# Graph attention, a spline-basis layer and three normalised graph-convolution layers

A Trainium2 kernel in raw Bass, and a series of changes to it. Each change is traced through the code, then its result is given.

The kernel counts edges into a dense node-by-node matrix with one-hot matmuls, turns it into attention weights, and gathers node features into `AGG` in `NG` = 3 column groups of 418 nodes. A second loop over the groups runs 18 units per group: the scalar, vector and pool engines build spline and `Silu` values in two-half buffers `kv`, `ka`, `kb`, `kc` and `kd`, split them into high and low halves in the six-slot ring `BHL`, and the tensor engine accumulates them in PSUM. The result is normalised and passed through three graph-convolution layers with batch statistics, and the last layer adds back `XR`, reloaded from DRAM over the bytes of `XH`. Engines run independently and are ordered by counting semaphores; some, such as `k_low`, `k_used` and `y_low`, are seeded by vector memsets with the number of free buffers. Many buffers share bytes in zones `Z1` to `Z4`, so a wait often protects an earlier reader of the same bytes.

## The inputs

The reference program's inputs, by name, type and shape:

~~~text
x: float32 [1250, 512]
src: int32 [20000]
dst: int32 [20000]
L0_gnn_W: float32 [512, 512]
L0_gnn_a: float32 [1024, 1]
L0_gnn_base_w: float32 [512, 512]
L0_gnn_spline_w: float32 [512, 512, 8]
L1_gnn_W: float32 [3, 512, 512]
L1_gnn_b: float32 [3, 512]
L1_gnn_gamma: float32 [3, 512]
L1_gnn_beta: float32 [3, 512]
~~~

## The kernel

This version passes the check below. Parts that the changes do not touch are left out, as marked.

~~~python
from contextlib import ExitStack
import concourse.bass as bass
from concourse import mybir
F32 = mybir.dt.float32
F32R = mybir.dt.float32r
F16 = mybir.dt.float16
I32 = mybir.dt.int32
ALU = mybir.AluOpType
ACT = mybir.ActivationFunctionType
AX = mybir.AxisListType.X
P = 128
N = 1250
D = 512
E = 20000
LAYERS = 3
NT = -(-N // P)
NP = NT * P
DC = D // P
NG = 3
G = 418
NGP = NG * G
TAIL = N - (NT - 1) * P
LASTG = N - (NG - 1) * G
HALF = NP // 2
HB = HALF // 2
SUB = P // 2
STEPS = NP // SUB
WIN = 10
CHUNKS = 160
WINDOWS = CHUNKS // WIN
EP = CHUNKS * P
NO_NODE = 4096
ROWS = 125
ROWLEN = E // ROWS
SPL = 8
KB = SPL + 1
BLK = DC * D
INV_STEP = 2.5
LEAK = 0.2
EPS = 1e-5
PAIR = 2
UNITS = KB * DC // PAIR
SUNITS = SPL * DC // PAIR
RING = 6
YB = 4
def build(nc, x, xT, src_c, dst_c, dst_flat, W, a, wk, gwT, gvec, outT):
    x1_dram = nc.dram_tensor("x1_scratch", (D, N), F32, kind="Internal").ap()
    with ExitStack() as ctx:
        def sem(name):
            return ctx.enter_context(nc.semaphore(name))
        base = 16512
        used = {}
        def at(name, col, shape, dt):
            size = 1
            for s in shape:
                size *= s
            size = size * (2 if dt == F16 else 4)
            used[name] = (col, col + -(-size // 4))
            return nc.alloc_sbuf_tensor_at(name, [P, *shape], dt, offset=base + 4 * col)
        Z1, Z2, Z3, Z4, Z5 = 0, 12800, 31232, 36352, 50432
        CT = at("CT", Z1, [NT, NP], F16)
# ... lines 62 to 64 left out
        XT = at("XT", Z1, [DC, NGP], F32)
        CF = at("CF", Z1, [NT, NP], F32R)
        WKf = at("WKf", Z2, [KB, BLK], F32)
        WKh = at("WKh", Z2, [KB, 2, BLK], F16)
        XH = at("XH", Z2, [DC, NP], F32R)
        XL = at("XL", Z2 + 5120, [DC, NP], F32R)
        GWf = at("GWf", Z2 + 10240, [DC, D], F32)
        GWH = at("GWH", Z2 + 12288, [DC, D], F32R)
        GWL = at("GWL", Z2 + 14336, [DC, D], F32R)
        C9 = at("C9", Z2 + 16384, [NP], F16)
        XR = at("XR", Z2, [DC, NGP], F32)
        hx = at("hx", Z3, [NT, D], F32)
        EX = at("EX", Z3, [2, 2, NP], F32)
        AGG = at("AGG", Z3, [DC, NGP], F32)
        Z = at("Z", Z3, [DC, NGP], F32)
        hH = at("hH", Z4, [NT, D], F16)
        hL = at("hL", Z4 + 2560, [NT, D], F16)
        OS = at("OS", Z4 + 5120, [2, WIN, HALF], F16)
        AL = at("AL", Z4 + 5120, [NT, NP], F16)
        U = at("U", Z4 + 5120, [NP], F32)
        SCR = at("SCR", Z4 + 6400, [NP], F32)
        MSK = at("MSK", Z4 + 7680, [2, NP], F16)
        DG = at("DG", Z4 + 8960, [2, NT, P], F32)
        OD = at("OD", Z4 + 11520, [2, WIN, P], F16)
        WAB = at("WAB", Z4 + 12800, [2, D], F32)
        PQ = at("PQ", Z4 + 11520, [2, NP], F32)
        WS = at("WS", Z4 + 11520, [BLK], F32)
        UC = PAIR * G
        kv, ka, kb, kc, kd = (at(f"k{n}", Z4 + i * 2 * UC, [2, UC], F32) for i, n in enumerate("vabcd"))
        BHL = at("BHL", Z4 + 10 * UC, [RING, 2, PAIR, G], F16)
        sq2 = at("sq2", Z4, [2, DC, G], F32)
        rst = at("rst", Z4 + 2 * DC * G, [2, G], F32)
        YH = at("YH", Z4, [NT, D], F32R)
        YL = at("YL", Z4 + 5120, [NT, D], F32R)
        ZT = at("ZT", Z4 + 10240, [2, NGP], F32)
        z5 = [Z5]
        def small(name, shape, dt=F32):
            h = at(name, z5[0], shape, dt)
            z5[0] = -(-used[name][1] // 8) * 8
            return h
# ... lines 105 to 142 left out
        JC = at("JC", Z4 + 5120, [STEPS, CHUNKS], F32)
        JW = at("JW", Z4 + 2560, [2 * DC, D], F16)
        JH = at("JH", Z4 + 5120, [2 * NT, D], F16)
        dsti2 = at("dsti2", Z4, [CHUNKS], I32)
        rowd = at("rowd", Z4 + 160, [ROWLEN], F32)
        DVD = at("DVD", Z4 + 5120, [NT, P], F32)
        tot = at("tot", Z4 + 320, [4, STEPS + 2], F32)
        bns = at("bns", Z4 + 13992, [NT, 6], F32)
        RDN = at("RDN", Z4 + 13568, [G], F32)
        bank = ctx.enter_context(nc.psum_tensor("bank", [P, 8, 512], F32))
# ... lines 153 to 158 left out
        att_in = sem("att_in")
        wk_in = sem("wk_in")
        xT_in = sem("xT_in")
        gw_in = sem("gw_in")
# ... lines 163 to 185 left out
        wa_spread = sem("wa_spread")
        wa_set = sem("wa_set")
        ln_rows = sem("ln_rows")
        h_rows = sem("h_rows")
# ... lines 190 to 201 left out
        agg_unit = sem("agg_unit")
        agg_out = sem("agg_out")
        rden_set = sem("rden_set")
        xpad_set = sem("xpad_set")
# ... lines 206 to 211 left out
        k_abs = sem("k_abs")
        k_clip = sem("k_clip")
        k_sq = sem("k_sq")
        k_cubea = sem("k_cubea")
# ... lines 216 to 218 left out
        k_high = sem("k_high")
        k_low = sem("k_low")
        k_used = sem("k_used")
        kan_copied = sem("kan_copied")
# ... lines 223 to 242 left out
        relu_set = sem("relu_set")
        xr_in = sem("xr_in")
        out_set = sem("out_set")
        stored = sem("stored")
        block = ctx.enter_context(nc.Block())
        @block.sync
        def _(sp):
            sp.dma_start(dsti[:, :], dst_c).then_inc(edges_in, 16)
            sp.dma_start(srci[:, :], src_c).then_inc(edges_in, 16)
            sp.dma_start(rowi[0:ROWS, :], bass.AP(dst_flat.tensor, 0, [[ROWLEN, ROWS], [1, ROWLEN + 1]])
                         ).then_inc(edges_in, 16)
            sp.dma_start(Wat[:, :, :], W.rearrange("(c p) o -> p c o", p=P)).then_inc(att_in, 16)
            sp.dma_start(abc[:, :, :].rearrange("p a b -> p (a b)"), bass.AP(a.tensor, 0, [[0, P], [1, 2 * D]])
                         ).then_inc(att_in, 16)
            sp.wait_ge(pads_set, 1)
            sp.dma_start(hx[:, 0:NT - 1, :], x[0:(NT - 1) * P, :].rearrange("(t p) d -> p t d", p=P)).then_inc(x_in, 16)
            sp.dma_start(hx[0:TAIL, NT - 1, :], x[(NT - 1) * P:N, :]).then_inc(x_in, 16)
            for i in range(KB):
                if i >= 1:
                    sp.wait_ge(wk_in, 16 * i)
                sp.dma_start(WKf[:, i, :].rearrange("p (c o) -> p c o", c=DC),
                             wk[i * D:(i + 1) * D, :].rearrange("(c p) o -> p c o", p=P)).then_inc(wk_in, 16)
            sp.dma_start(gpar[:, :, :, :], gvec).then_inc(gpar_in, 16)
            sp.wait_ge(agg_unit, (DC + 1) * NG)
            sp.dma_start(XT[:, :, 0:N], xT.rearrange("(c p) n -> p c n", p=P)).then_inc(xT_in, 16)
            sp.wait_ge(kan_copied, NG + 1)
            sp.dma_start(x1_dram.rearrange("(c p) n -> p c n", p=P), XT[:, :, 0:N]).then_inc(x1_out, 16)
            for l in range(LAYERS):
                if l > 0:
                    sp.wait_ge(gw_low, l)
                else:
                    sp.wait_ge(k_used, NG * UNITS + RING)
                sp.dma_start(GWf[:, :, :], gwT[l].rearrange("(c p) o -> p c o", p=P)).then_inc(gw_in, 16)
            sp.wait_ge(y_done, LAYERS * NT)
            sp.wait_ge(x1_out, 16)
            sp.dma_start(XR[:, :, 0:N], x1_dram.rearrange("(c p) n -> p c n", p=P)).then_inc(xr_in, 16)
            for c in range(DC):
                sp.wait_ge(out_set, c + 1)
                sp.dma_start(outT[c * P:(c + 1) * P, :], Z[:, c, 0:N]).then_inc(stored, 16)
            sp.wait_ge(stored, 16 * DC)
        @block.gpsimd
        def _(pool):
            nc.gpsimd.memset(hx[:, NT - 1, :], 0.0).then_inc(pads_set, 1)
            nc.gpsimd.iota(iota[:, :], pattern=[[1, HALF]], base=0, channel_multiplier=0,
                           allow_small_or_imprecise_dtypes=True).then_inc(consts_set, 1)
            nc.gpsimd.memset(ident[:, :], 0.0)
            pool.drain()
            nc.gpsimd.affine_select(out=ident[:, :], in_=ident[:, :], compare_op=ALU.not_equal, fill=1.0, base=0,
                                    pattern=[[-1, P]], channel_multiplier=1)
            pool.drain()
            nc.gpsimd.tensor_copy(ident16[:, :], ident[:, :]).then_inc(consts_set, 1)
            for t in range(NT):
                pool.wait_ge(h_high, t + 1)
                nc.gpsimd.tensor_tensor(hL[:, t, :], hx[:, t, :], hH[:, t, :], ALU.subtract).then_inc(h_low, 1)
            for j in range(NT):
                pool.wait_ge(att_high, j + 1)
                nc.gpsimd.tensor_tensor(AL[:, j, :], EX[:, j % 2, 0, :], CT[:, j, :], ALU.subtract).then_inc(att_low, 1)
            for i in range(KB):
                pool.wait_ge(wk_high, i + 1)
                nc.gpsimd.tensor_tensor(WKh[:, i, 1, :], WS[:, :], WKh[:, i, 0, :], ALU.subtract).then_inc(wk_low, 1)
            pool.wait_ge(agg_unit, (DC + 1) * NG)
            nc.gpsimd.memset(XT[:, :, N:NGP], 0.0).then_inc(xpad_set, 1)
            with pool.Fori(0, NG) as g:
                for u in range(SUNITS):
                    pool.wait_ge(k_sq, g * SUNITS + (u + 1))
                    nc.gpsimd.tensor_tensor(kd[:, u % 2, :], kd[:, u % 2, :], kb[:, u % 2, :], ALU.mult
                                            ).then_inc(k_cubeb, 1)
            pool.wait_ge(k_used, NG * UNITS + RING)
            nc.gpsimd.memset(XH[:, :, NGP:NP].bitcast(F32), 0.0).then_inc(xpads_zero, 1)
            nc.gpsimd.memset(XL[:, :, NGP:NP].bitcast(F32), 0.0).then_inc(xpads_zero, 1)
            def split_weights(l):
                nc.gpsimd.tensor_copy(GWH[:, :, :], GWf[:, :, :]).then_inc(gw_high, 1)
                pool.wait_ge(gw_high, l + 1)
                nc.gpsimd.tensor_tensor(GWL[:, :, :], GWf[:, :, :], GWH[:, :, :].bitcast(F32), ALU.subtract
                                        ).then_inc(gw_low, 1)
            pool.wait_ge(gw_in, 16)
            split_weights(0)
            nc.gpsimd.tensor_copy(C9[:, :], C16[:, NT - 1, :]).then_inc(c9_set, 1)
            pool.wait_ge(c9_set, 1)
            pool.wait_ge(x1_out, 16)
            pool.wait_ge(ln_dev, NG)
            for t in range(NT):
                if t >= NT // 2:
                    pool.wait_ge(cf_copied, t)
                src = C9[:, :] if t == NT - 1 else C16[:, t, :]
                nc.gpsimd.tensor_copy(CF[:, t, :], src).then_inc(cf_copied, 1)
            for t in range(NT):
                pool.wait_ge(cf_copied, t + 1)
                d = CF[:, t, t * P:(t + 1) * P]
                nc.gpsimd.tensor_tensor(d, d.bitcast(F32), ident[:, :], ALU.add).then_inc(cf_set, 1)
            for l in range(1, LAYERS):
                pool.wait_ge(gw_in, 16 * (l + 1))
                pool.wait_ge(y_done, NT * l)
                split_weights(l)
        @block.scalar
        def _(act):
            act.wait_ge(wa_spread, 1)
            nc.scalar.copy(WAB[:, :, :], bank[:, 4:6, :]).then_inc(wa_set, 1)
            def copy_sub(t, half, n):
                act.wait_ge(sub_counted, n + 2)
                for s in range(2):
                    src = bank[s * SUB:(s + 1) * SUB, 2 * half:2 * half + 2, 0:HB]
                    dst = CT[half * SUB:(half + 1) * SUB, bass.ds(t, 1), s * HALF:(s + 1) * HALF]
                    ins = nc.scalar.copy(dst.rearrange("p a (b c) -> p (a b) c", b=2), src)
                ins.then_inc(sub_copied, 1)
            with act.Fori(0, KB) as t:
                for half in range(2):
                    copy_sub(t, half, 2 * t + (half + 1))
                act.drain()
                act.wait_ge(wk_in, 16 * t + 16)
                act.wait_ge(wa_set, 1)
                nc.scalar.activation(bank[:, 4:8, :].rearrange("p b c -> p (b c)"),
                                     WKf[:, bass.ds(t, 1), :].rearrange("p a b -> p (a b)"), ACT.Square,
                                     accum_out=wss[:, bass.ds(t, 1)]).then_inc(squares, 1)
            for half in range(2):
                copy_sub(NT - 1, half, 2 * (NT - 1) + half + 1)
            for t in range(NT):
                for b in range(2):
                    act.wait_ge(tposed, 2 * t + b + 1)
                    nc.scalar.copy(C16[:, 5 * b:5 * b + 5, t * P:(t + 1) * P],
                                   bank16[:, 2 * (t % 2) + b, 0:5 * P].rearrange("p (s c) -> p s c", s=5)
                                   ).then_inc(tposed_out, 1)
                if t == 4:
                    act.wait_ge(ln_rowvar, 1)
                    nc.scalar.activation(lnr[:, 0, :], lnr[:, 0, :], ACT.Sqrt).then_inc(ln_rowstd, 1)
            act.wait_ge(ln_rows, 1)
            for t in range(NT):
                nc.scalar.activation(hx[:, t, :], hx[:, t, :], ACT.Relu, bias=lnr[:, 1, t:t + 1],
                                     scale=lnr[:, 0, t:t + 1]).then_inc(h_rows, 1)
            for t in range(NT):
                act.wait_ge(h_rows, t + 1)
                nc.scalar.copy(hH[:, t, :], hx[:, t, :]).then_inc(h_high, 1)
            act.wait_ge(degs_done, 1)
            nc.scalar.activation(dvc[:, :], bank[:, 0, 0:NT], ACT.Sqrt, bias=1.0).then_inc(degs_out, 1)
            act.wait_ge(sumsq_done, 1)
            nc.scalar.activation(wsc[:, 2:3], bank[:, 7, 0:1], ACT.Sqrt, bias=tiny[:, 0:1]).then_inc(norm_set, 1)
            act.wait_ge(pq_spread, 1)
            nc.scalar.copy(PQ[:, 0, :], bank[:, 0:3, :].rearrange("p b c -> p (b c)")[:, 0:NP])
            nc.scalar.copy(PQ[:, 1, :], bank[:, 3:6, :].rearrange("p b c -> p (b c)")[:, 0:NP]).then_inc(pq_set, 1)
            act.wait_ge(pq_set, 1)
            act.wait_ge(h_low, NT)
            def exponentials(j):
                if j >= 2:
                    act.wait_ge(att_low, j - 1)
                for k in range(2):
                    ins = nc.scalar.activation(EX[:, j % 2, k, :], PQ[:, k, :], ACT.Exp, bias=mx[:, 4 + k, j:j + 1])
                ins.then_inc(exps, 1)
            exponentials(0)
            for j in range(NT):
                if j + 1 < NT:
                    exponentials(j + 1)
                act.wait_ge(att_f32, j + 1)
                nc.scalar.copy(CT[:, j, :], EX[:, j % 2, 0, :]).then_inc(att_high, 1)
            act.wait_ge(wscale_set, 1)
            for i in range(KB):
                if i > 0:
                    act.wait_ge(wk_low, i)
                nc.scalar.mul(WS[:, :], WKf[:, i, :], wsc[:, 0:1]).then_inc(wk_scaled, 1)
                act.wait_ge(wk_scaled, i + 1)
                nc.scalar.copy(WKh[:, i, 0, :], WS[:, :]).then_inc(wk_high, 1)
            act.wait_ge(agg_out, NG * DC)
            with act.Fori(0, NG) as g:
                def distance(u):
                    act.wait_ge(agg_out, NG * DC)
                    src = AGG[:, PAIR * (u % 2):PAIR * (u % 2) + PAIR, bass.ds(g * G, G)]
                    nc.scalar.activation(kv[:, u % 2, :].rearrange("p (c n) -> p c n", c=PAIR), src, ACT.Abs,
                                         bias=cen[:, u // 2:u // 2 + 1], scale=INV_STEP).then_inc(k_abs, 1)
                def high(u):
                    act.wait_ge(k_used, g * UNITS + (u + 1))
                    nc.scalar.copy(BHL[:, u % RING, 0, :, :], kc[:, u % 2, :].rearrange("p (c n) -> p c n", c=PAIR)
                                   ).then_inc(k_high, 1)
                distance(0)
                for u in range(SUNITS):
                    if u + 1 < SUNITS:
                        distance(u + 1)
                    act.wait_ge(k_clip, g * SUNITS + (u + 1))
                    act.wait_ge(k_low, g * UNITS + (u + 1))
                    nc.scalar.activation(kc[:, u % 2, :], ka[:, u % 2, :], ACT.Square, scale=(1.0 / 6.0) ** 0.5)
                    nc.scalar.activation(kd[:, u % 2, :], kb[:, u % 2, :], ACT.Square, scale=(4.0 / 6.0) ** 0.5
                                         ).then_inc(k_sq, 1)
                    if u >= 1:
                        act.wait_ge(k_val, g * SUNITS + u)
                        high(u - 1)
                act.wait_ge(k_low, g * UNITS + (SUNITS + 1))
                act.wait_ge(k_val, g * SUNITS + SUNITS)
                high(SUNITS - 1)
                for u in range(SUNITS, UNITS):
                    src = AGG[:, PAIR * (u % 2):PAIR * (u % 2) + PAIR, bass.ds(g * G, G)]
                    nc.scalar.activation(kc[:, u % 2, :].rearrange("p (c n) -> p c n", c=PAIR), src, ACT.Silu
                                         ).then_inc(k_silu, 1)
                    act.wait_ge(k_silu, g * (UNITS - SUNITS) + (u - SUNITS + 1))
                    if u + 1 < UNITS:
                        act.wait_ge(k_low, g * UNITS + (u + 2))
                    high(u)
            def deviation(g):
                act.wait_ge(ln_var, g + 1)
                if g >= 2:
                    act.wait_ge(ln_y, g - 1)
                nc.scalar.activation(rst[:, g % 2, :], bank[:, 6 + g % 2, 0:G], ACT.Sqrt, bias=tiny[:, 1:2],
                                     scale=1.0 / D).then_inc(ln_std, 1)
            def high_part(g):
                act.wait_ge(ln_y, g + 1)
                nc.scalar.activation(XH[:, :, g * G:(g + 1) * G], AGG[:, :, g * G:(g + 1) * G], ACT.Relu
                                     ).then_inc(x_high, 1)
            for g in range(NG):
                act.wait_ge(ln_dev, g + 1)
                if g >= 2:
                    act.wait_ge(ln_var, g - 1)
                nc.scalar.activation(sq2[:, g % 2, :, :], AGG[:, :, g * G:(g + 1) * G], ACT.Square).then_inc(ln_sqr, 1)
                if g >= 1:
                    deviation(g - 1)
                    high_part(g - 1)
            deviation(NG - 1)
            high_part(NG - 1)
            def layer(l, last):
                for t in range(NT):
                    act.wait_ge(y_done, l * NT + (t + 1))
                    nc.scalar.mul(YH[:, t, :], bank[:, t % YB, :], dvc[:, t:t + 1]).then_inc(y_high, 1)
                for c in range(DC):
                    act.wait_ge(bn_var, l * DC + (c + 1))
                    nc.scalar.activation(bnc[:, 2, c:c + 1], bnm[:, 1:2], ACT.Sqrt, bias=tiny[:, 1:2]).then_inc(bn_std, 1)
                    act.wait_ge(bn_set, l * DC + (c + 1))
                    nc.scalar.activation(Z[:, c, :], Z[:, c, :], ACT.Relu, bias=bnc[:, 1, c:c + 1],
                                         scale=bnc[:, 0, c:c + 1]).then_inc(relu_set, 1)
                    if not last:
                        act.wait_ge(relu_set, l * DC + (c + 1))
                        nc.scalar.copy(XH[:, c, 0:NGP], Z[:, c, :]).then_inc(x_high, 1)
            with act.Fori(0, LAYERS - 1) as l:
                layer(l, False)
            layer(LAYERS - 1, True)
        @block.vector
        def _(dve):
            V = nc.vector
            def each(ap, n):
                return bass.AP(ap.tensor, ap.offset, [ap.ap[0], [0, n], ap.ap[1]])
            def wide(ap, m):
                return bass.AP(ap.tensor, ap.offset, [ap.ap[0], ap.ap[1], [0, m]])
            def diagonals(out, cols, done):
                n = out.shape[1]
                V.tensor_tensor(out, each(ident[:, :], n), wide(cols, P), ALU.mult).then_inc(done, 1)
            V.memset(ones[:, :], 1.0)
            V.memset(ones16[:, :], 1.0)
            V.memset(zero16[:, :], 0.0)
            V.memset(cnt[:, :], 0.0)
            V.memset(koff[:, :], 0.0)
            for p in range(SPL):
                V.memset(cen[:, p:p + 1], 0.5 * SPL - 0.5 - p)
            V.memset(tiny[:, 0:1], 1e-30)
            V.memset(tiny[:, 1:2], EPS)
            dve.drain()
            V.memset(wsc[:, :], 0.0).then_inc(consts2_set, 1)
            for i, (free, n) in enumerate(((sub_counted, 2), (g_onehots_used, 2), (sub_copied, 2), (k_used, RING),
                                           (k_low, 2), (kan_copied, 1), (y_low, YB), (z_out, YB))):
                V.memset(junk[:, i:i + 1], 0.0).then_inc(free, n)
            dve.wait_ge(edges_in, 48)
# ... lines 498 to 546 left out
            def window(first, half, buf, ready):
                V.tensor_scalar(kwin[:, buf, :], key[:, bass.ds(first, WIN)], koff[:, 0:1], None, ALU.subtract)
                V.tensor_copy(swin[:, buf, :], srcm[:, bass.ds(first, WIN)])
                dve.drain()
                for k in range(WIN):
                    V.tensor_scalar(OD[:, buf, k, :], iota[:, 0:P], kwin[:, buf, k:k + 1], None, ALU.is_equal)
                    ins = V.tensor_scalar(OS[:, buf, k, :], iota[:, :], swin[:, buf, k:k + 1], None, ALU.is_equal)
                    if k % (WIN // 2) == WIN // 2 - 1:
                        ins.then_inc(ready, 1)
            def next_step():
                V.tensor_scalar(koff[:, 0:1], koff[:, 0:1], float(P), None, ALU.add)
                dve.drain()
# ... lines 559 to 588 left out
            V.scalar_tensor_tensor(lnr[:, 1, :], mv[:, :, 0], -1.0, lnr[:, 0, :], ALU.mult, ALU.mult).then_inc(ln_rows, 1)
            dve.wait_ge(wa_set, 1)
            for t in range(NT):
                dve.wait_ge(h_rows, t + 1)
# ... lines 593 to 640 left out
            for g in range(NG):
# ... lines 642 to 648 left out
                for c in range(DC):
                    dve.wait_ge(agg_unit, u + 2 + c)
                    V.tensor_tensor(AGG[:, c, g * G:(g + 1) * G], bank[:, (u + 1 + c) % 8, 0:G], RDN[:, :], ALU.mult
                                    ).then_inc(agg_out, 1)
            V.reciprocal(dvc[:, :], dvc[:, :])
            dve.drain()
# ... lines 655 to 658 left out
            with dve.Fori(0, NG) as g:
                def low(u):
                    dve.wait_ge(k_high, g * UNITS + (u + 1))
                    V.tensor_tensor(BHL[:, u % RING, 1, :, :].rearrange("p c n -> p (c n)"), kc[:, u % 2, :],
                                    BHL[:, u % RING, 0, :, :].rearrange("p c n -> p (c n)"), ALU.subtract).then_inc(k_low, 1)
                for u in range(SUNITS + 1):
                    if u >= 2:
                        low(u - 2)
                    if u >= 1:
                        v = (u - 1) % 2
                        dve.wait_ge(k_sq, g * SUNITS + u)
                        V.tensor_tensor(kc[:, v, :], kc[:, v, :], ka[:, v, :], ALU.mult).then_inc(k_cubea, 1)
                    if u < SUNITS:
                        dve.wait_ge(k_abs, g * SUNITS + (u + 1))
                        V.tensor_scalar(ka[:, u % 2, :], kv[:, u % 2, :], 2.0, 2.0, ALU.min, ALU.subtract)
                        V.tensor_scalar(kb[:, u % 2, :], kv[:, u % 2, :], 1.0, 1.0, ALU.min, ALU.subtract
                                        ).then_inc(k_clip, 1)
                    if u >= 1:
                        dve.wait_ge(k_cubea, g * SUNITS + u)
                        dve.wait_ge(k_cubeb, g * SUNITS + u)
                        V.tensor_tensor(kc[:, v, :], kd[:, v, :], kc[:, v, :], ALU.subtract).then_inc(k_val, 1)
                for u in range(SUNITS - 1, UNITS):
                    low(u)
                dve.wait_ge(k_used, g * UNITS + (UNITS + RING))
                dve.wait_ge(xT_in, 16)
                dve.wait_ge(xpad_set, 1)
                for c in range(DC):
                    xc = XT[:, c, bass.ds(g * G, G)]
                    ins = V.scalar_tensor_tensor(xc, bank[:, c, 0:G], wsc[:, 1:2], xc, ALU.mult, ALU.add)
                ins.then_inc(kan_copied, 1)
            def centered(g):
                dve.wait_ge(ln_sum, g + 1)
                for c in range(DC):
                    ins = V.scalar_tensor_tensor(AGG[:, c, g * G:(g + 1) * G], bank[:, 4 + g % 2, 0:G], -1.0 / D,
                                                 XT[:, c, g * G:(g + 1) * G], ALU.mult, ALU.add)
                ins.then_inc(ln_dev, 1)
            def normalized(g):
                dve.wait_ge(ln_std, g + 1)
                V.reciprocal(rst[:, g % 2, :], rst[:, g % 2, :])
                dve.drain()
                for c in range(DC):
                    y = AGG[:, c, g * G:(g + 1) * G]
                    ins = V.tensor_tensor(y, y, rst[:, g % 2, :], ALU.mult)
                ins.then_inc(ln_y, 1)
            def split_low(g):
                dve.wait_ge(x_high, g + 1)
                y = slice(g * G, (g + 1) * G)
                V.scalar_tensor_tensor(XL[:, :, y], AGG[:, :, y], 0.0, XH[:, :, y].bitcast(F32), ALU.max, ALU.subtract
                                       ).then_inc(x_low, 1)
            centered(0)
            for g in range(NG):
                if g + 1 < NG:
                    centered(g + 1)
                normalized(g)
                if g >= 1:
                    split_low(g - 1)
            split_low(NG - 1)
            dve.wait_ge(gpar_in, 16)
            def finish(l, c, last):
                if last:
                    dve.wait_ge(xr_in, 16)
                    dve.wait_ge(relu_set, l * DC + (c + 1))
                    V.tensor_tensor(Z[:, c, 0:N], Z[:, c, 0:N], XR[:, c, 0:N], ALU.add).then_inc(out_set, 1)
                else:
                    dve.wait_ge(x_high, l * DC + (NG + c + 1))
                    V.tensor_tensor(XL[:, c, 0:NGP], Z[:, c, :], XH[:, c, 0:NGP].bitcast(F32), ALU.subtract
                                    ).then_inc(x_low, 1)
            def layer(l, last):
                for t in range(NT):
                    dve.wait_ge(y_high, l * NT + (t + 1))
                    V.scalar_tensor_tensor(YL[:, t, :], bank[:, t % YB, :], dvc[:, t:t + 1], YH[:, t, :].bitcast(F32),
                                           ALU.mult, ALU.subtract).then_inc(y_low, 1)
                for c in range(DC):
                    for g in range(NG):
                        u = c * NG + g
                        dve.wait_ge(z_done, l * (DC * NG) + (u + 1))
                        V.tensor_tensor(Z[:, c, g * G:(g + 1) * G], bank[:, YB + u % YB, 0:G],
                                        dvb[:, g * G:(g + 1) * G], ALU.mult).then_inc(z_out, 1)
                    dve.drain()
                    for g in range(NG):
                        V.bn_stats(bnz[:, g, :], Z[:, c, g * G:min((g + 1) * G, N)])
                    dve.drain()
                    V.bn_aggr(bnm[:, :], bnz[:, :, :]).then_inc(bn_var, 1)
                    if c >= 1:
                        finish(l, c - 1, last)
                    dve.wait_ge(bn_std, l * DC + (c + 1))
                    b, gamma, beta = (gpar[:, k, bass.ds(l, 1), c] for k in range(3))
                    V.reciprocal(bnc[:, 2, c:c + 1], bnc[:, 2, c:c + 1])
                    V.tensor_tensor(bnc[:, 3, c:c + 1], bnm[:, 0:1], b, ALU.add)
                    dve.drain()
                    V.tensor_tensor(bnc[:, 0, c:c + 1], bnc[:, 2, c:c + 1], gamma, ALU.mult)
                    V.tensor_tensor(bnc[:, 3, c:c + 1], b, bnc[:, 3, c:c + 1], ALU.subtract)
                    dve.drain()
                    V.scalar_tensor_tensor(bnc[:, 1, c:c + 1], bnc[:, 3, c:c + 1], bnc[:, 0, c:c + 1], beta,
                                           ALU.mult, ALU.add).then_inc(bn_set, 1)
                finish(l, DC - 1, last)
            with dve.Fori(0, LAYERS - 1) as l:
                layer(l, False)
            layer(LAYERS - 1, True)
        @block.tensor
        def _(pe):
            mm = nc.tensor.matmul
            pe.wait_ge(consts2_set, 1)
            pe.wait_ge(counts_done, 1)
            mm(bank[0:1, 0, 0:STEPS + 2], ones[:, 0:1], cnt[:, :], start=True, stop=True).then_inc(totals_done, 1)
            def spread(b0, dg, n, done=None):
                for i in range(n):
                    ins = mm(bank[:, b0 + i // 4, (i % 4) * P:(i % 4 + 1) * P], ones[:, :], dg[:, i, :],
                             start=True, stop=True)
                if done is not None:
                    ins.then_inc(done, 1)
            pe.wait_ge(wa_diag, 1)
            spread(4, DG[:, 0, :, :], 2 * DC, wa_spread)
            pe.wait_ge(ctl_set, 1)
            def count(half, buf, n, ready, used, start, stop):
                for k in range(WIN):
                    if k % (WIN // 2) == 0:
                        pe.wait_ge(ready, n * 2 + (k // (WIN // 2) + 1))
                    for b in range(2):
                        ins = mm(bank[:, 2 * half + b, 0:HB], OD[:, buf, k, :], OS[:, buf, k, b * HB:(b + 1) * HB],
                                 start=(start and k == 0), stop=(stop and k == WIN - 1))
                return ins.then_inc(used, 1)
            bad = pe.value_load(ctl[0:1, STEPS:STEPS + 1], min_val=0, max_val=1 << 20)
            with pe.If(bad > 0):
                with pe.Fori(0, NT) as t:
                    for half in range(2):
                        pe.wait_ge(sub_copied, t * 2 + (half + 1))
                        for b in range(2):
                            mm(bank[:, 2 * half + b, 0:HB], ones16[:, :], zero16[:, :], start=True, stop=False)
                        with pe.Fori(0, WINDOWS // 2) as w:
                            for buf in range(2):
                                n = ((t * 2 + half) * (WINDOWS // 2) + w) * 2 + buf
                                count(half, buf, n, g_onehots, g_onehots_used, False, False)
                        for b in range(2):
                            ins = mm(bank[:, 2 * half + b, 0:HB], ones16[:, :], zero16[:, :], start=False, stop=True)
                        ins.then_inc(sub_counted, 1)
                pe.nop()
            with pe.Else():
                with pe.Fori(0, NT) as t:
                    for half in range(2):
                        pe.wait_ge(sub_copied, t * 2 + (half + 1))
                        count(half, half, t * 2 + half, onehots, sub_counted, True, True)
                pe.nop()
            pe.wait_ge(sub_copied, 2 + STEPS)
            for t in range(NT):
                for b in range(2):
                    if t >= 2:
                        pe.wait_ge(tposed_out, 2 * t + b - 3)
                    for s in range(5):
                        ins = nc.tensor.transpose(bank16[:, 2 * (t % 2) + b, s * P:(s + 1) * P],
                                                  CT[:, t, (5 * b + s) * P:(5 * b + s + 1) * P], ident16[:, :])
                    ins.then_inc(tposed, 1)
            pe.wait_ge(tposed_out, 2 * NT)
            for t in range(NT):
                for s in range(NT):
                    ins = mm(bank[:, 0, t:t + 1], C16[:, s, t * P:(t + 1) * P], ones16[:, 0:1], start=(s == 0),
                             stop=(s == NT - 1))
            ins.then_inc(degs_done, 1)
# ... lines 817 to 826 left out
            def attend(g, k, j):
                cols = slice(g * G, (g + 1) * G)
                if k == 0:
                    parts = [(ones16[:, :], CT), (ones16[:, :], AL)]
                else:
                    fh, fl = (h[:, j, (k - 1) * P:k * P] for h in (hH, hL))
                    parts = [(fh, CT), (fh, AL), (fl, CT)]
                for i, (lhs, m) in enumerate(parts):
                    ins = mm(bank[:, ((DC + 1) * g + k) % 8, 0:G], lhs, m[:, j, cols],
                             start=(j == 0 and i == 0), stop=(j == NT - 1 and i == len(parts) - 1))
                if j == NT - 1:
                    ins.then_inc(agg_unit, 1)
# ... lines 839 to 844 left out
            for g in range(1, NG):
                for k in range(DC + 1):
                    before = (DC + 1) * g + k - 8
                    if before >= 0:
# ... lines 849 to 851 left out
                        else:
                            pe.wait_ge(agg_out, DC * pg + pk)
                    for j in range(NT):
                        attend(g, k, j)
            pe.wait_ge(agg_out, DC * NG)
            pe.wait_ge(dv_diag, 1)
            spread(5, DG[:, 0, :, :], NT, dv_spread)
            pe.wait_ge(wk_low, KB)
            with pe.Fori(0, NG) as g:
                for u in range(UNITS):
                    pe.wait_ge(k_low, g * UNITS + (u + 3))
                    if u == 0:
                        pe.wait_ge(kan_copied, g + 1)
                    for o in range(DC):
                        for q in range(PAIR):
# ... lines 867 to 869 left out
                            for i, (lhs, rhs) in enumerate(((wh, bh), (wh, bl), (wl, bh))):
                                ins = mm(bank[:, o, 0:G], lhs, rhs, start=(u == 0 and q == 0 and i == 0),
                                         stop=(u == UNITS - 1 and q == PAIR - 1 and i == 2))
                    ins.then_inc(k_used, 1)
            def sums(b, src, done):
                for c in range(DC):
                    ins = mm(bank[:, b, 0:G], ones[:, :], src(c), start=(c == 0), stop=(c == DC - 1))
                ins.then_inc(done, 1)
            def means(g):
                if g >= 2:
                    pe.wait_ge(ln_dev, g - 1)
                sums(4 + g % 2, lambda c: XT[:, c, g * G:(g + 1) * G], ln_sum)
            def variances(g):
                pe.wait_ge(ln_sqr, g + 1)
                if g >= 2:
                    pe.wait_ge(ln_y, g - 1)
                sums(6 + g % 2, lambda c: sq2[:, g % 2, c, :], ln_var)
# ... lines 887 to 894 left out
            def layer(l):
                pe.wait_ge(gw_low, l + 1)
                for t in range(NT):
                    pe.wait_ge(y_low, l * NT + (t + 1))
                    for c in range(DC):
                        xh, xl = (X[:, c, t * P:(t + 1) * P] for X in (XH, XL))
                        for i, (lhs, rhs) in enumerate(((xh, GWH), (xh, GWL), (xl, GWH))):
                            ins = mm(bank[:, t % YB, :], lhs, rhs[:, c, :], start=(c == 0 and i == 0),
                                     stop=(c == DC - 1 and i == 2))
                    ins.then_inc(y_done, 1)
                pe.wait_ge(y_low, l * NT + (NT + YB))
                pe.wait_ge(cf_set, NT)
                for o in range(DC):
                    for g in range(NG):
                        u = o * NG + g
                        pe.wait_ge(z_out, l * (DC * NG) + (u + 1))
                        for j in range(NT):
                            for i, Y in enumerate((YH, YL)):
                                ins = mm(bank[:, YB + u % YB, 0:G], Y[:, j, o * P:(o + 1) * P],
                                         CF[:, j, g * G:(g + 1) * G], start=(j == 0 and i == 0),
                                         stop=(j == NT - 1 and i == 1))
                        ins.then_inc(z_done, 1)
# ... lines 917 to 920 left out
_ORDER = ["x", "xT", "src_c", "dst_c", "dst_flat", "W", "a", "wk", "gwT", "gvec"]
def kernel(**inputs):
# ... lines 923 to 943 left out
    aps = [nc.dram_tensor(f"in_{k}", arrays[k].shape, mybir.dt.from_np(arrays[k].dtype), kind="ExternalInput").ap()
           for k in _ORDER]
    out = nc.dram_tensor("outT", (D, N), F32, kind="ExternalOutput").ap()
# ... lines 947 to 950 left out
~~~

## The check

Each version is built for the chip and then run in the instruction-level simulator with its race detector on. The run must end, and the outputs must be finite and agree with the reference within bounds. A version can fail by a data race (a PSUM bank conflict among them), a semaphore race, a deadlock, NaN or inf, wrong values, a read of memory that it has not written, or a refusal by the build. The simulator fills memory that was never written with NaN and refuses most reads of bytes that still belong to an earlier tile.

## Change 1, to the kernel above

~~~diff
--- before.py
+++ after.py
@@ -348,9 +348,8 @@
             with act.Fori(0, KB) as t:
                 for half in range(2):
                     copy_sub(t, half, 2 * t + (half + 1))
+                act.wait_ge(wk_in, 16 * t + 16)
                 act.drain()
-                act.wait_ge(wk_in, 16 * t + 16)
-                act.wait_ge(wa_set, 1)
                 nc.scalar.activation(bank[:, 4:8, :].rearrange("p b c -> p (b c)"),
                                      WKf[:, bass.ds(t, 1), :].rearrange("p a b -> p (a b)"), ACT.Square,
                                      accum_out=wss[:, bass.ds(t, 1)]).then_inc(squares, 1)
@@ -403,7 +402,6 @@
             act.wait_ge(agg_out, NG * DC)
             with act.Fori(0, NG) as g:
                 def distance(u):
-                    act.wait_ge(agg_out, NG * DC)
                     src = AGG[:, PAIR * (u % 2):PAIR * (u % 2) + PAIR, bass.ds(g * G, G)]
                     nc.scalar.activation(kv[:, u % 2, :].rearrange("p (c n) -> p c n", c=PAIR), src, ACT.Abs,
                                          bias=cen[:, u // 2:u // 2 + 1], scale=INV_STEP).then_inc(k_abs, 1)
@@ -411,9 +409,12 @@
                     act.wait_ge(k_used, g * UNITS + (u + 1))
                     nc.scalar.copy(BHL[:, u % RING, 0, :, :], kc[:, u % 2, :].rearrange("p (c n) -> p c n", c=PAIR)
                                    ).then_inc(k_high, 1)
+                act.wait_ge(agg_out, (g + 1) * DC)
                 distance(0)
                 for u in range(SUNITS):
                     if u + 1 < SUNITS:
+                        if u >= 1:
+                            act.wait_ge(k_clip, g * SUNITS + u)
                         distance(u + 1)
                     act.wait_ge(k_clip, g * SUNITS + (u + 1))
                     act.wait_ge(k_low, g * UNITS + (u + 1))
@@ -423,16 +424,14 @@
                     if u >= 1:
                         act.wait_ge(k_val, g * SUNITS + u)
                         high(u - 1)
-                act.wait_ge(k_low, g * UNITS + (SUNITS + 1))
                 act.wait_ge(k_val, g * SUNITS + SUNITS)
                 high(SUNITS - 1)
                 for u in range(SUNITS, UNITS):
+                    act.wait_ge(k_low, g * UNITS + (u + 1))
                     src = AGG[:, PAIR * (u % 2):PAIR * (u % 2) + PAIR, bass.ds(g * G, G)]
                     nc.scalar.activation(kc[:, u % 2, :].rearrange("p (c n) -> p c n", c=PAIR), src, ACT.Silu
                                          ).then_inc(k_silu, 1)
                     act.wait_ge(k_silu, g * (UNITS - SUNITS) + (u - SUNITS + 1))
-                    if u + 1 < UNITS:
-                        act.wait_ge(k_low, g * UNITS + (u + 2))
                     high(u)
             def deviation(g):
                 act.wait_ge(ln_var, g + 1)
~~~

The change reorders the `act.drain()`, drops the `wa_set` wait, and rearranges the scalar engine's `agg_out`, `k_clip` and `k_low` waits in the group loop. Two things are to be checked: whether the `WAB` copy has finished reading `bank` before the first `Square` writes `bank[:, 4:8]`, and whether each `Silu` write of `kc` comes after `low(u - 2)` has read that half.

The `WAB` copy is the scalar engine's first instruction and reads `bank[:, 4:6, :]`. Two calls of `copy_sub` follow, then the wait on `wk_in`, then `act.drain()`, then the `Square`. The Trainium skill's page "PSUM — Partial Sum Buffer" states that a drain waits for the engine to go fully idle, so the copy has ended before the `Square` writes banks 4 to 7.

`k_low` is seeded with 2, and `low` adds one per unit, 18 per group. Waiting for `g * UNITS + (u + 1)` therefore needs u - 1 calls in the group, the last being `low(u - 2)`, which reads `kc[:, u % 2, :]`. At u = 17 that is `low(15)`, which waits for `high(15)`, issued before the `Silu` loop.

The `agg_out` wait for 12 before `act.Fori` covers every `(g + 1) * DC`. The added `k_clip` wait for `g * SUNITS + u` repeats the count that the preceding iteration waited for, so it is already met.

Verdict: it passes the check.

Result: the version passed the check.

## Change 2, to the kernel above

~~~diff
--- before.py
+++ after.py
@@ -423,7 +423,6 @@
                     if u >= 1:
                         act.wait_ge(k_val, g * SUNITS + u)
                         high(u - 1)
-                act.wait_ge(k_low, g * UNITS + (SUNITS + 1))
                 act.wait_ge(k_val, g * SUNITS + SUNITS)
                 high(SUNITS - 1)
                 for u in range(SUNITS, UNITS):
~~~

The change removes the scalar engine's wait on `k_low` that stood before `high(SUNITS - 1)`. Two things are to be checked: whether the `k_val` wait orders the read of `kc` in `low(SUNITS - 2)` before the first `Silu` writes that half, and whether the `k_low` wait left in the `Silu` loop orders `low(SUNITS - 1)` before the second `Silu`.

On its trip u = 16 the vector engine issues `low(14)`, then the multiply that increments `k_cubea`, waits for that increment, and issues the subtract that brings `k_val` to `g * SUNITS + SUNITS`. `low(14)` reads `kc[:, 0, :]`, the half that the `Silu` at u = 16 writes. The Trainium skill's page "VectorE: DVE Perf Modes" shows an operation's last input consumed before the next one issues, so a completed multiply means that `low(14)` has done its reading. The scalar engine waits for that `k_val` count before `high(15)` and the `Silu`.

`k_low` is seeded with 2 and gains 18 per group. At u = 16 the loop's `act.wait_ge(k_low, g * UNITS + (u + 2))` asks for 18 beyond `g * UNITS`, which is sixteen calls, `low(0)` to `low(15)`. It stands before `high(16)`, hence before the `Silu` at u = 17, which writes the half that `low(15)` reads. `low(15)` waits for `high(15)`, already issued, so the count arrives.

Verdict: it passes the check.

Result: the version passed the check.

## Change 3, on top of change 1

This one passes the check and is taken as given; a later change starts from it.

~~~diff
--- before.py
+++ after.py
@@ -348,8 +348,9 @@
             with act.Fori(0, KB) as t:
                 for half in range(2):
                     copy_sub(t, half, 2 * t + (half + 1))
+                act.drain()
                 act.wait_ge(wk_in, 16 * t + 16)
-                act.drain()
+                act.wait_ge(wa_set, 1)
                 nc.scalar.activation(bank[:, 4:8, :].rearrange("p b c -> p (b c)"),
                                      WKf[:, bass.ds(t, 1), :].rearrange("p a b -> p (a b)"), ACT.Square,
                                      accum_out=wss[:, bass.ds(t, 1)]).then_inc(squares, 1)
@@ -402,6 +403,7 @@
             act.wait_ge(agg_out, NG * DC)
             with act.Fori(0, NG) as g:
                 def distance(u):
+                    act.wait_ge(agg_out, NG * DC)
                     src = AGG[:, PAIR * (u % 2):PAIR * (u % 2) + PAIR, bass.ds(g * G, G)]
                     nc.scalar.activation(kv[:, u % 2, :].rearrange("p (c n) -> p c n", c=PAIR), src, ACT.Abs,
                                          bias=cen[:, u // 2:u // 2 + 1], scale=INV_STEP).then_inc(k_abs, 1)
@@ -409,7 +411,6 @@
                     act.wait_ge(k_used, g * UNITS + (u + 1))
                     nc.scalar.copy(BHL[:, u % RING, 0, :, :], kc[:, u % 2, :].rearrange("p (c n) -> p c n", c=PAIR)
                                    ).then_inc(k_high, 1)
-                act.wait_ge(agg_out, (g + 1) * DC)
                 distance(0)
                 for u in range(SUNITS):
                     if u + 1 < SUNITS:
@@ -428,6 +429,7 @@
                 high(SUNITS - 1)
                 for u in range(SUNITS, UNITS):
                     act.wait_ge(k_low, g * UNITS + (u + 1))
+                    act.wait_ge(agg_out, NG * DC)
                     src = AGG[:, PAIR * (u % 2):PAIR * (u % 2) + PAIR, bass.ds(g * G, G)]
                     nc.scalar.activation(kc[:, u % 2, :].rearrange("p (c n) -> p c n", c=PAIR), src, ACT.Silu
                                          ).then_inc(k_silu, 1)
~~~

## Change 4, on top of change 1

~~~diff
--- before.py
+++ after.py
@@ -409,7 +409,6 @@
                     act.wait_ge(k_used, g * UNITS + (u + 1))
                     nc.scalar.copy(BHL[:, u % RING, 0, :, :], kc[:, u % 2, :].rearrange("p (c n) -> p c n", c=PAIR)
                                    ).then_inc(k_high, 1)
-                act.wait_ge(agg_out, (g + 1) * DC)
                 distance(0)
                 for u in range(SUNITS):
                     if u + 1 < SUNITS:
@@ -715,7 +714,6 @@
             dve.wait_ge(gpar_in, 16)
             def finish(l, c, last):
                 if last:
-                    dve.wait_ge(xr_in, 16)
                     dve.wait_ge(relu_set, l * DC + (c + 1))
                     V.tensor_tensor(Z[:, c, 0:N], Z[:, c, 0:N], XR[:, c, 0:N], ALU.add).then_inc(out_set, 1)
                 else:
@@ -753,6 +751,7 @@
                 finish(l, DC - 1, last)
             with dve.Fori(0, LAYERS - 1) as l:
                 layer(l, False)
+            dve.wait_ge(xr_in, 16)
             layer(LAYERS - 1, True)
         @block.tensor
         def _(pe):
~~~

The change removes the per-group `agg_out` wait before `distance(0)` and moves the vector engine's `xr_in` wait from `finish` to just before the last `layer` call. Two things are to be checked: whether the `agg_out` wait before `act.Fori` covers every read of `AGG` in `distance`, and whether `xr_in` can reach 16 without the last layer's `y_low` increments.

`act.wait_ge(agg_out, NG * DC)` before `act.Fori` asks for 12, and the vector engine adds one per product into `AGG`, four in each of three groups. Every `distance` stands behind that wait in the scalar queue, so the reads of `AGG` remain ordered.

`xr_in` is raised by the load into `XR`, which the sync engine issues after `sp.wait_ge(y_done, LAYERS * NT)`, a wait for 30. `y_done` rises once per tile, after `pe.wait_ge(y_low, l * NT + (t + 1))`. `y_low` is seeded with `YB` = 4 and gains ten in each of layers 0 and 1, so it holds 24 when the vector engine stops at the moved `dve.wait_ge(xr_in, 16)`.

In layer 2 the first four tiles need 21 to 24 and bring `y_done` to 24; the fifth needs 25. The `YL` writes that would add to `y_low` stand behind the moved wait. The vector engine waits for the load, the load for `y_done`, and the tensor engine for `y_low`, so none of the three proceeds.

Verdict: it deadlocks.

Result: the version deadlocked.

~~~text
DeadlockException: Deadlock detected!
simulate(): machine quiescent with 52 timeline(s) still parked — deadlock:
  core 0 I-1001: parked on DeviceAcquire { device: Engine { engine: Activation, component: WAIT_STAGE }, role: OTHER, parts: DeviceParts { mask: 65535, mode: 0 } }
  core 0 I-1003: parked on DeviceAcquire { device: Engine { engine: Activation, component: WAIT_STAGE }, role: OTHER, parts: DeviceParts { mask: 65535, mode: 0 } }
  core 0 I-1005: parked on DeviceAcquire { device: Engine { engine: Activation, component: WAIT_STAGE }, role: OTHER, parts: DeviceParts { mask: 65535, mode: 0 } }
  core 0 I-1007: parked on DeviceAcquire { device: Engine { engine: Activation, component: WAIT_STAGE }, role: OTHER, parts: DeviceParts { mask: 65535, mode: 0 } }
[cut]
~~~

## Change 5, on top of change 3

~~~diff
--- before.py
+++ after.py
@@ -414,8 +414,6 @@
                 distance(0)
                 for u in range(SUNITS):
                     if u + 1 < SUNITS:
-                        if u >= 1:
-                            act.wait_ge(k_clip, g * SUNITS + u)
                         distance(u + 1)
                     act.wait_ge(k_clip, g * SUNITS + (u + 1))
                     act.wait_ge(k_low, g * UNITS + (u + 1))
@@ -425,6 +423,7 @@
                     if u >= 1:
                         act.wait_ge(k_val, g * SUNITS + u)
                         high(u - 1)
+                act.wait_ge(k_low, g * UNITS + (SUNITS + 1))
                 act.wait_ge(k_val, g * SUNITS + SUNITS)
                 high(SUNITS - 1)
                 for u in range(SUNITS, UNITS):
~~~

The change removes the `k_clip` wait before `distance(u + 1)` and adds a `k_low` wait before `high(SUNITS - 1)`. Two things are to be checked: whether the previous iteration's `k_clip` wait orders the clips' reads of `kv` before `distance(u + 1)` overwrites that half, and whether `k_low` can reach `g * UNITS + (SUNITS + 1)` before `high(SUNITS - 1)` has run.

`distance(u + 1)` writes `kv[:, (u + 1) % 2, :]`, which the two clips of unit u - 1 read. The second clip increments `k_clip`, which is not among the seeded semaphores, so its count after unit u - 1 is `g * SUNITS + u`. Iteration u - 1 on the scalar engine passes a wait for that number before its `Square` instructions, hence before iteration u reaches `distance(u + 1)`. For u = 0, the half being overwritten was read by unit 15 of the preceding group, and that group's last iteration waited for all 16 of its counts.

`k_low` is seeded with 2 and gains 18 per group, so `g * UNITS + (SUNITS + 1)` needs fifteen calls in the group, up to `low(14)`. `low(14)` waits for `k_high` to reach `g * UNITS` + 15, which `high(14)` supplies. The scalar engine issues `high(u - 1)` at u = 15, ahead of the added wait. The vector engine places `low(14)` first on its trip u = 16, after the fifteenth `k_val` that `high(14)` needs. No step in this chain needs `high(15)`.

Verdict: it passes the check.

Result: the version passed the check.

## Change 6, to the kernel above

~~~diff
--- before.py
+++ after.py
@@ -431,8 +431,6 @@
                     nc.scalar.activation(kc[:, u % 2, :].rearrange("p (c n) -> p c n", c=PAIR), src, ACT.Silu
                                          ).then_inc(k_silu, 1)
                     act.wait_ge(k_silu, g * (UNITS - SUNITS) + (u - SUNITS + 1))
-                    if u + 1 < UNITS:
-                        act.wait_ge(k_low, g * UNITS + (u + 2))
                     high(u)
             def deviation(g):
                 act.wait_ge(ln_var, g + 1)
~~~

The change removes the conditional `k_low` wait that stood before `high(u)` in the scalar engine's `Silu` loop. Two things are to be checked: whether the `Silu` at `u = SUNITS + 1` writes its half of `kc` only after `low(SUNITS - 1)` has read it, and whether the next group's first `Square` into `kc` comes after `low(UNITS - 2)`.

`low(15)` reads `kc[:, 1, :]` on the vector engine once `high(15)` has raised `k_high`, and the `Silu` at u = 17 writes that half. The scalar engine's last `k_low` wait asks for `g * UNITS` + 17; with the seed of 2 that is fifteen calls, ending at `low(14)`. Its `k_val` wait is met by the subtract of unit 15, which the vector engine issues before `low(15)`. In between, `k_silu` counts the scalar engine's own work, and `high(16)` waits for `k_used` at `g * UNITS` + 17. With the seed of 6 that is eleven consumed units, which proves only up to `low(10)`.

For the next group, the first `Square` waits for `k_low` at `(g + 1) * UNITS` + 1, seventeen calls of group `g`, so `low(16)` is done with `kc[:, 0, :]`. That place holds.

In the first group already, the `Silu` at u = 17 may overwrite `kc[:, 1, :]` while `low(15)` still reads it, and `low(15)` would then subtract the stored spline high half from a `Silu` value.

Verdict: it fails with a data race.

Result: the version failed with a data race.

~~~text
RaceCondition: Single-core race (core 0)
WRITE(kc_83) without proper synchronization with prior op READ(kc_83) which is DVE instruction #773, but this WRITE is only synchronized with DVE instructions through #772.
Prior Instruction I-1846 : DVE TensorTensor wait:S[k_high]>=R[DVE_tmp_1843] out=[dt.float16@BHL_85_set+5852:[[10032, 128], [1, 836]]] in=[dt.float32@kc_83_set+836:[[1672, 128], [1, 836]], dt.float16@BHL_85_set+5016:[[10032, 128], [1, 836]]] op=AluOpType.subtract  update:S[k_low]++1
Current Instruction I-865 : ACT Activation out=[dt.float32@kc_83_set+836:[[1672, 128], [1, 836]]] in=[dt.float32@AGG_66_set:R[Activation_tmp_643][[5016, 128], [1254, 2], [1, 418]], 0, 1, 0] func=ActivationFunctionType.Silu  update:S[k_silu]++1
~~~

## Change 7, on top of change 2

~~~diff
--- before.py
+++ after.py
@@ -403,7 +403,6 @@
             act.wait_ge(agg_out, NG * DC)
             with act.Fori(0, NG) as g:
                 def distance(u):
-                    act.wait_ge(agg_out, NG * DC)
                     src = AGG[:, PAIR * (u % 2):PAIR * (u % 2) + PAIR, bass.ds(g * G, G)]
                     nc.scalar.activation(kv[:, u % 2, :].rearrange("p (c n) -> p c n", c=PAIR), src, ACT.Abs,
                                          bias=cen[:, u // 2:u // 2 + 1], scale=INV_STEP).then_inc(k_abs, 1)
@@ -715,7 +714,6 @@
             dve.wait_ge(gpar_in, 16)
             def finish(l, c, last):
                 if last:
-                    dve.wait_ge(xr_in, 16)
                     dve.wait_ge(relu_set, l * DC + (c + 1))
                     V.tensor_tensor(Z[:, c, 0:N], Z[:, c, 0:N], XR[:, c, 0:N], ALU.add).then_inc(out_set, 1)
                 else:
~~~

The change removes the `agg_out` wait inside `distance` and the vector engine's `xr_in` wait inside `finish`. Two things are to be checked: whether the `agg_out` wait before `act.Fori` covers every group's reads of `AGG`, and whether the read of `XR` in `finish` is ordered after the completion of the load into `XR` by some remaining wait.

`act.wait_ge(agg_out, NG * DC)` before `act.Fori` asks for 12, which is all the products into `AGG`, three groups of four. Every `distance` follows it in the scalar queue, so the reads of `AGG` in all groups stay ordered.

The sync engine issues the load into `XR` once `y_done` is 30, and the transfer raises `xr_in`. In the last layer, `finish` for c = 0 now waits only for `relu_set` at 2 * 4 + 1 = 9 before it reads `XR[:, c, 0:N]`. That count comes from the scalar engine after `bn_set`, which follows `bn_var`, `z_out` and `z_done`: matmul and statistics work that runs beside the load and never waits for it.

The Trainium skill's page "DMA: Bandwidth & Descriptors" says that only the full 16 on a transfer's semaphore means all its data has landed. The vector engine's layer code keeps no such wait, so its add may read `XR` before the data arrives, where the bytes still hold the layer input `XH`.

Verdict: it fails with a data race.

Result: the version failed with a data race.

~~~text
RaceCondition: Single-core race (core 0)
READ(XR_63) without proper synchronization with prior op WRITE(XR_63) that updates xr_in to 16, but this READ only waited on xr_in >= 0. The prior op is SDMA packets on HWDGE queue of SP (qSPDynamicHW) engines 0,1,2,3,4,5,6,7,8,9,10,11,12,13,14,15 (#22 on engine 0).
Prior Instruction I-177 :  SP DMACopy wait:S[x1_out]>=16 out=[dt.float32@XR_63_set:[[5016, 128], [1254, 4], [1, 1250]]] in=[dt.float32@x1_scratch_set:[[1250, 128], [160000, 4], [1, 1250]]] queue=qSPDynamicHW mode=Copy oob_is_err=True cce_op=AluOpType.bypass single_packet=False ant_dge_precooked=True  update:S[xr_in]+=16
[cut]
~~~
